# A change to a kernel

A Trainium2 kernel in raw Bass. Each change is traced through the code before it is run; then its result is given, and at the end why.

## The inputs

From the reference program:

~~~python
kernel_name = 'mk_seq_preln_d1_jaxref_r8_f87ca2'
~~~

The reference program's inputs, by name, type and shape:

~~~text
L0_attn_x: float32 [8, 256, 128]
L0_attn_W1q: float32 [128, 128]
L0_attn_b1q: float32 [128]
L0_attn_W2q: float32 [128, 128]
L0_attn_b2q: float32 [128]
L0_attn_W1k: float32 [128, 128]
L0_attn_b1k: float32 [128]
L0_attn_W2k: float32 [128, 128]
L0_attn_b2k: float32 [128]
L0_attn_W1v: float32 [128, 128]
L0_attn_b1v: float32 [128]
L0_attn_W2v: float32 [128, 128]
L0_attn_b2v: float32 [128]
L0_attn_ln_w: float32 [128]
L0_attn_ln_b: float32 [128]
L0_ffn_gamma_x: float32 [128]
L0_ffn_gamma_slot: float32 [128]
L0_ffn_slot_embeds: float32 [8, 64, 128]
L0_ffn_w1: float32 [128, 512]
L0_ffn_w2: float32 [512, 128]
~~~

## The kernel

This version passes the check below. Parts that the changes do not touch are left out, as marked.

~~~python
from contextlib import ExitStack
import concourse.bass as bass
from concourse import mybir
F32 = mybir.dt.float32
F32R = mybir.dt.float32r
ALU = mybir.AluOpType
ACT = mybir.ActivationFunctionType
AX = mybir.AxisListType
LN_EPS = 1e-5
RMS_EPS = 1e-12
HI, LO = 0, 1
ATTN, ROUTE, EXPERT = range(3)
def build(nc, x, W1q, b1q, W2q, b2q, W1k, b1k, W2k, b2k, W1v, b1v, W2v, b2v, ln_w, ln_b,
          gamma_x, gamma_slot, slot_embeds, w1, w2, out):
    B, T, C = x.shape
    P = 128
    NT = T // P
    E = slot_embeds.shape[0] * slot_embeds.shape[1]
    NE = E // P
    HID = w1.shape[1]
    NH = HID // P
    NG = 2
    GH = NH // NG
    assert C == P and NT == 2 and NE == 4 and NH == 4
    inv_scale = 1.0 / float((C * T) ** 0.5)
    SW = T + P
    X_GROUPS = [(0, 1), (1, 3), (3, 5), (5, B)]
# ... lines 28 to 30 left out
    with ctx:
        def sb(name, shape, dt=F32):
            return ctx.enter_context(nc.sbuf_tensor(name, [P] + list(shape), dt))
        def sem(name):
            return ctx.enter_context(nc.semaphore(name))
# ... lines 36 to 53 left out
        slotT_s = sb("slotT_s", [2, E], F32R)
        w1_raw = sb("w1_raw", [HID])
        w1_s = sb("w1_s", [2, HID], F32R)
        w2_raw = sb("w2_raw", [NH, C])
        w2_s = sb("w2_s", [2, NH, C], F32R)
        ident = sb("ident", [P])
        mask = sb("mask", [SW])
        minus_half = sb("minus_half", [B * NT])
        gelu_warm = sb("gelu_warm", [1])
        x_bst = sb("x_bst", [B, NT, 6])
        x_mv = sb("x_mv", [B, NT, 2])
        x_ve = sb("x_ve", [B * NT])
        x_rs = sb("x_rs", [B * NT])
# ... lines 67 to 86 left out
        z_cur = sb("z_cur", [NT, C])
        x1_all = sb("x1_all", [B, NT, C])
        z_all = sb("z_all", [B, NT, C])
        zT_all = sb("zT_all", [B, 2, T], F32R)
        slots_all = sb("slots_all", [B, 2, E], F32R)
        CT_all = sb("CT_all", [B, NE, T])
        ZC_all = sb("ZC_all", [B, NT])
        rZC_all = sb("rZC_all", [B, NT])
        z_st = sb("z_st", [NT, C])
        zT_st = sb("zT_st", [2, T], F32R)
        nmC = sb("nmC", [NT])
        nmD = sb("nmD", [NE])
        ZD = sb("ZD", [NE])
        rZD = sb("rZD", [NE])
        Cx = sb("Cx", [NT, E])
        Dx = sb("Dx", [NE, T])
        Dn = sb("Dn", [NE, T])
        D_sb = sb("D_sb", [NT, E])
        CT_st = sb("CT_st", [NE, T])
        h_f = sb("h_f", [NG, GH, E])
        h_hi = sb("h_hi", [NG, GH, E], F32R)
        h_lo = sb("h_lo", [NG, GH, E], F32R)
        PT_sb = sb("PT_sb", [E])
        P_sb = sb("P_sb", [NE, C])
        out_sb = sb("out_sb", [NT, C])
        ps = ctx.enter_context(nc.psum_tensor("ps", [P, 8, 512], F32))
        xT_ps = ps[:, 0, 0:T]
        hqk_ps = ps[:, 1, :].rearrange("p (m t) -> p m t", m=2)
        hv_ps = ps[:, 2, 0:T]
        qk_ps = ps[:, 3, :].rearrange("p (m t) -> p m t", m=2)
        v_ps = ps[:, 4, 0:NT * C].rearrange("p (t c) -> p t c", t=NT)
        s_ps = ps[:, 5, 0:SW]
        a_ps = ps[:, 6, 0:NT * C].rearrange("p (t c) -> p t c", t=NT)
        zT_ps = ps[:, 7, 0:T]
        slotT_ps = ps[:, 0, :]
        L_ps = ps[:, 1:3, :]
        LT_ps = ps[:, 3:5, :].rearrange("p k (e t) -> p (k e) t", e=2)
        D_ps = ps[:, 5:7, :]
        CT_ps = ps[:, 5:7, :].rearrange("p k (e t) -> p (k e) t", e=2)
        slots_ps = ps[:, 0, :]
        h_ps = [ps[:, 3:5, :], ps[:, 1:3, :]]
        PT_ps = ps[:, 7, :]
        P_ps = ps[:, 5, :].rearrange("p (e c) -> p e c", e=NE)
        out_ps = ps[:, 6, 0:NT * C].rearrange("p (t c) -> p t c", t=NT)
        ld_x = [sem(f"ld_x{g}") for g in range(len(X_GROUPS))]
        ld_W1, ld_W2, ld_b1, ld_b2, ld_rows, ld_slot, ld_w = (
            sem("ld_W1"), sem("ld_W2"), sem("ld_b1"), sem("ld_b2"), sem("ld_rows"), sem("ld_slot"),
            sem("ld_w"))
        ident_set, mask_set, half_set, gelu_warmed = (
            sem("ident_set"), sem("mask_set"), sem("half_set"), sem("gelu_warmed"))
# ... lines 137 to 148 left out
        xb_ready, x1_ready = sem("xb_ready"), sem("x1_ready")
        z_stats, z_moments, z_u_set, z_w_set, z_rstd, z_ready = (
            sem("z_stats"), sem("z_moments"), sem("z_u_set"), sem("z_w_set"), sem("z_rstd"), sem("z_ready"))
        x1_saved, z_saved = sem("x1_saved"), sem("z_saved")
        z_turned, zT_hi, zT_lo = sem("z_turned"), sem("zT_hi"), sem("zT_lo")
        z_staged, zT_staged = sem("z_staged"), sem("zT_staged")
        LT_mm, L_mm, D_max, C_max = sem("LT_mm"), sem("L_mm"), sem("D_max"), sem("C_max")
        D_exp, C_exp, ZD_inv, ZC_inv, Dn_ready = (
            sem("D_exp"), sem("C_exp"), sem("ZD_inv"), sem("ZC_inv"), sem("Dn_ready"))
        D_turned, D_ready, C_turned, CT_ready = sem("D_turned"), sem("D_ready"), sem("C_turned"), sem("CT_ready")
        slots_mm, slots_hi, slots_lo = sem("slots_mm"), sem("slots_hi"), sem("slots_lo")
        CT_staged = sem("CT_staged")
        h_mm, h_ready, h_hi_ready, h_lo_ready, PT_mm = (
            sem("h_mm"), sem("h_ready"), sem("h_hi_ready"), sem("h_lo_ready"), sem("PT_mm"))
        PT_ready, P_turned, P_ready, out_mm, out_ready = (
            sem("PT_ready"), sem("P_turned"), sem("P_ready"), sem("out_mm"), sem("out_ready"))
        out_stored = sem("out_stored")
        block = ctx.enter_context(nc.Block())
        SCHEDULE = [(ATTN, -1, 4), (ATTN, 4, B - 1), (ATTN, B - 1, B + 1), (ROUTE, -1, 0), (ATTN, B + 1, B + 2),
                    (ROUTE, 0, 1), (ATTN, B + 2, B + 3), (ROUTE, 1, 2), (ROUTE, 2, B - 2),
                    (ROUTE, B - 2, B - 1), (EXPERT, -1, 0), (ROUTE, B - 1, B), (EXPERT, 0, 2),
                    (EXPERT, 2, B - 1), (EXPERT, B - 1, B + 1)]
        LOOPS = [(ATTN, 4, B - 1), (ROUTE, 2, B - 2), (EXPERT, 2, B - 1)]
        def run(eng, phases, before):
            for part in SCHEDULE:
                phase, k0, k1 = part
                stages = phases[phase]
                if part in LOOPS:
                    before.get((phase, k0), lambda: None)()
                    if not stages:
                        continue
                    offsets = [o for o, _ in stages]
                    with eng.Fori(k0, k1) as k:
                        at = {o: in_register(eng, k + o, k0 + o, k1 - 1 + o) for o in range(min(offsets), max(offsets) + 2)}
                        for o, stage in stages:
                            stage(at[o], at[o + 1])
                else:
                    for k in range(k0, k1):
                        before.get((phase, k), lambda: None)()
                        for o, stage in stages:
                            if 0 <= k + o < B:
                                stage(k + o, k + o + 1)
        def in_register(eng, value, least, most):
            return eng.snap(eng.to_reg(value), min_val=least, max_val=most)
        def last_batch(b):
            return isinstance(b, int) and b == B - 1
        def freed(eng, semaphore, count):
            if not (isinstance(count, int) and count <= 0):
                eng.wait_ge(semaphore, count)
        def own_instruction(eng):
            eng.wait_ge(half_set, 1)
        @block.sync
        def _(sp):
# ... lines 202 to 215 left out
            def save_x1(b, n):
                own_instruction(sp)
                sp.wait_ge(x1_ready, n)
                sp.dma_start(x1_all[:, b], x1_cur[:, :, :]).then_inc(x1_saved, 16)
            def save_z(b, n):
                own_instruction(sp)
                sp.wait_ge(z_ready, n)
                sp.dma_start(z_all[:, b], z_cur[:, :, :]).then_inc(z_saved, 16)
            def stage_zT(b, n):
                own_instruction(sp)
                sp.wait_ge(zT_hi, n)
                sp.wait_ge(zT_lo, n)
                freed(sp, L_mm, b)
                sp.dma_start(zT_st[:, :, :].bitcast(F32), zT_all[:, b].bitcast(F32)).then_inc(zT_staged, 16)
            def stage_z(b, n):
                landed = 16 * n if isinstance(n, int) else in_register(sp, 16 * n, 16, 16 * B)
                own_instruction(sp)
                sp.wait_ge(z_saved, landed)
                freed(sp, slots_mm, b)
                sp.dma_start(z_st[:, :, :], z_all[:, b]).then_inc(z_staged, 16)
            def stage_CT(b, n):
                if last_batch(b):
                    return
                own_instruction(sp)
                sp.wait_ge(CT_ready, n)
                freed(sp, out_mm, b)
                sp.dma_start(CT_st[:, :, :], CT_all[:, b]).then_inc(CT_staged, 16)
            def store(b, n):
                own_instruction(sp)
                sp.wait_ge(out_ready, n)
                sp.dma_start(out_v[:, b], out_sb[:, :, :]).then_inc(out_stored, 16)
            run(sp, [[(-2, save_x1), (-2, save_z)], [(0, stage_z), (2, stage_zT)], [(0, stage_CT), (-1, store)]],
                {(ATTN, B - 1): lambda: stage_zT(0, 1)})
            sp.wait_ge(out_stored, 16 * B)
        @block.gpsimd
        def _(pool):
            nc.gpsimd.memset(minus_half[:, :], -0.5).then_inc(half_set, 1)
            nc.gpsimd.memset(ident[:, :], 0.0).then_inc(ident_set, 1)
            nc.gpsimd.memset(mask[:, :], inv_scale).then_inc(mask_set, 1)
            pool.wait_ge(ident_set, 1)
            nc.gpsimd.affine_select(out=ident[:, :], in_=ident[:, :], compare_op=ALU.not_equal, fill=1.0,
                                    base=0, pattern=[[-1, P]], channel_multiplier=1).then_inc(ident_set, 1)
            for row, b in ((b2v_row, b2v), (lnw_row, ln_w)):
                pool.dma_start(row[:, :], b.partition_broadcast(P)).then_inc(ld_rows, 16)
            def load_slots():
                pool.dma_start(slot_raw[:, :, :],
                               slot_embeds.rearrange("e t c -> (e t) c").rearrange("(k p) c -> p k c", p=P)
                               ).then_inc(ld_slot, 16)
                pool.dma_start(gx_col[:, :], gamma_x[:, None]).then_inc(ld_slot, 16)
                pool.dma_start(gs_col[:, :], gamma_slot[:, None]).then_inc(ld_slot, 16)
            def mask_triangles():
                pool.wait_ge(mask_set, 1)
                for c0 in (0, T):
                    tri = mask[:, c0:c0 + P]
                    nc.gpsimd.affine_select(out=tri, in_=tri, compare_op=ALU.is_ge, fill=0.0, base=0,
                                            pattern=[[1, P]], channel_multiplier=-1).then_inc(mask_set, 1)
            def x_rsqrt(g):
                b0, b1 = X_GROUPS[g]
                cols = slice(b0 * NT, b1 * NT)
                pool.wait_ge(half_set, 1)
                pool.wait_ge(x_moments, g + 1)
                nc.gpsimd.tensor_scalar(x_ve[:, cols], x_mv[:, b0:b1, :, 1].rearrange("p b t -> p (b t)"),
                                        LN_EPS, 1.0, ALU.add, ALU.mult).then_inc(x_eps, 1)
                pool.wait_ge(x_eps, g + 1)
                nc.gpsimd.tensor_tensor(x_rs[:, cols], x_ve[:, cols], minus_half[:, 0:(b1 - b0) * NT], ALU.pow
                                        ).then_inc(x_rstd, 1)
            def slot_rsqrt():
                pool.wait_ge(slot_ms_set, 1)
                nc.gpsimd.tensor_tensor(slot_r[:, :], slot_ms[:, :], minus_half[:, 0:NE], ALU.pow
                                        ).then_inc(slot_r_set, 1)
            def experts_rest(i, w_s, w_raw):
                pool.wait_ge(w_hi, i + 1)
                nc.gpsimd.tensor_tensor(w_s[:, LO], w_raw, w_s[:, HI].bitcast(F32), ALU.subtract).then_inc(w_lo, 1)
            def x_plus_bias(b, n):
                freed(pool, x1_ready, b)
                nc.gpsimd.tensor_tensor(xb[:, :, :], x_sb[:, b],
                                        lnb_row[:, :].unsqueeze(1).to_broadcast([P, NT, C]), ALU.add
                                        ).then_inc(xb_ready, 1)
            def a_rsqrt(b, n):
                own_instruction(pool)
                pool.wait_ge(a_moments, n)
                nc.gpsimd.tensor_scalar(a_ve[:, :], a_mv[:, :, 1], LN_EPS, 1.0, ALU.add, ALU.mult
                                        ).then_inc(a_eps, 1)
                pool.wait_ge(a_eps, n)
                freed(pool, x1_ready, b)
                nc.gpsimd.tensor_tensor(a_rs[:, :], a_ve[:, :], minus_half[:, 0:NT], ALU.pow).then_inc(a_rstd, 1)
            def z_rsqrt(b, n):
                pool.wait_ge(z_w_set, n)
                nc.gpsimd.tensor_tensor(z_rs[:, :], z_w[:, :], minus_half[:, 0:NT], ALU.pow).then_inc(z_rstd, 1)
            def z_normalise(b, n):
                landed = 16 * b if isinstance(b, int) else in_register(pool, 16 * b, 16, 16 * B)
                own_instruction(pool)
                pool.wait_ge(z_rstd, n)
                freed(pool, z_turned, b)
                freed(pool, z_saved, landed)
                for t in range(NT):
                    last = nc.gpsimd.tensor_scalar(z_cur[:, t], x1_cur[:, t], z_nm[:, t:t + 1], z_rs[:, t:t + 1],
                                                   ALU.add, ALU.mult)
                last.then_inc(z_ready, 1)
            def D_normalise(b, n):
                own_instruction(pool)
                pool.wait_ge(ZD_inv, n)
                freed(pool, D_turned, b)
                for e in range(NE):
                    last = nc.gpsimd.tensor_scalar(Dn[:, e], Dx[:, e], rZD[:, e:e + 1], 1.0, ALU.mult, ALU.mult)
                last.then_inc(Dn_ready, 1)
            def before_start():
                x_rsqrt(0)
                pool.dma_start(lnb_row[:, :], ln_b.partition_broadcast(P)).then_inc(ld_rows, 16)
            def before_0():
                x_rsqrt(1)
                mask_triangles()
            def before_1():
                pool.wait_ge(ld_rows, 48)
                load_slots()
                x_rsqrt(2)
            def before_2():
                experts_rest(0, w1_s, w1_raw[:, :])
            def before_3():
                x_rsqrt(3)
                slot_rsqrt()
            run(pool, [[(-1, x_plus_bias), (-2, z_rsqrt), (-2, z_normalise), (-1, a_rsqrt)],
                       [(1, D_normalise)], []],
                {(ATTN, -1): before_start, (ATTN, 0): before_0, (ATTN, 1): before_1, (ATTN, 2): before_2,
                 (ATTN, 3): before_3, (ATTN, B - 1): lambda: experts_rest(1, w2_s, w2_raw[:, :, :])})
        @block.scalar
        def _(act):
            act.wait_ge(half_set, 1)
            nc.scalar.activation(gelu_warm[:, :], minus_half[:, 0:1], ACT.Gelu).then_inc(gelu_warmed, 1)
            def x_group(g):
                act.wait_ge(ld_x[g], 16)
                act.wait_ge(x_rstd, g + 1)
                act.wait_ge(x_nb_set, g + 1)
            def x_normalise(b, n):
                freed(act, x_turned, b)
                for t in range(NT):
# ... lines 352 to 354 left out
                last.then_inc(xn_ready, 1)
            def hidden_qk(b, n):
                freed(act, v_mm, b)
                act.wait_ge(hid_mm, 2 * b + 1)
                for m in range(2):
                    nc.scalar.activation(hidT[:, m], hqk_ps[:, m], ACT.Gelu, bias=b1_col[:, m:m + 1]
                                         ).then_inc(hid_ready, 1)
            def hidden_v(b, n):
                act.wait_ge(hid_mm, 2 * b + 2)
                nc.scalar.activation(hidT[:, 2], hv_ps, ACT.Gelu, bias=b1_col[:, 2:3]).then_inc(hid_ready, 1)
            def xT_round(b, n):
                act.wait_ge(x_turned, n)
                freed(act, hid_mm, 2 * b)
                nc.scalar.copy(xT_s[:, HI], xT_ps).then_inc(xT_hi, 1)
            def qk(b, n):
                act.wait_ge(qk_mm, n)
                freed(act, s_mm, b)
                for m in range(2):
                    nc.scalar.activation(qkT[:, m], qk_ps[:, m], ACT.Identity, bias=b2_col[:, m:m + 1]
                                         ).then_inc(qk_ready, 1)
            def zT_round(b, n):
                act.wait_ge(z_turned, n)
                nc.scalar.copy(zT_all[:, b, HI], zT_ps).then_inc(zT_hi, 1)
            def round_experts():
                act.wait_ge(ld_w, 32)
                nc.scalar.copy(w1_s[:, HI], w1_raw[:, :]).then_inc(w_hi, 1)
                nc.scalar.copy(w2_s[:, HI], w2_raw[:, :, :]).then_inc(w_hi, 1)
            def slot_squares():
                act.wait_ge(ld_slot, 48)
                for e in range(NE):
                    nc.scalar.activation(slot_sq[:, e], slot_raw[:, e], ACT.Square,
                                         accum_out=slot_ss[:, e:e + 1]).then_inc(slot_sq_done, 1)
            def slot_round():
                act.wait_ge(slot_turned, 1)
                act.wait_ge(gg_set, 1)
                nc.scalar.activation(slotT_s[:, HI], slotT_ps, ACT.Identity, scale=gg_col[:, 0:1]
                                     ).then_inc(slotT_hi, 1)
            def D_back(b, n):
                act.wait_ge(D_turned, n)
                freed(act, slots_mm, b)
                nc.scalar.copy(D_sb[:, :, :], D_ps).then_inc(D_ready, 1)
            def exp_D(b, n):
                act.wait_ge(D_max, n)
                freed(act, Dn_ready, b)
                freed(act, ZD_inv, b)
                for e in range(NE):
                    last = nc.scalar.activation(Dx[:, e], LT_ps[:, e], ACT.Exp, bias=nmD[:, e:e + 1],
                                                accum_out=ZD[:, e:e + 1])
                last.then_inc(D_exp, 1)
            def slots_round(b, n):
                act.wait_ge(slots_mm, n)
                nc.scalar.activation(slots_all[:, b, HI], slots_ps, ACT.Identity, scale=gx_col[:, 0:1]
                                     ).then_inc(slots_hi, 1)
            def exp_C(b, n):
                act.wait_ge(C_max, n)
                freed(act, C_turned, b)
                for t in range(NT):
                    last = nc.scalar.activation(Cx[:, t], L_ps[:, t], ACT.Exp, bias=nmC[:, t:t + 1],
                                                accum_out=ZC_all[:, b, t:t + 1])
                last.then_inc(C_exp, 1)
            def gelu_group(g):
                def stage(b, n):
                    act.wait_ge(h_mm, NG * b + g + 1)
                    freed(act, h_lo_ready, NG * b + g - 1)
                    nc.scalar.activation(h_f[:, g], h_ps[g], ACT.Gelu).then_inc(h_ready, 1)
                    act.wait_ge(h_ready, NG * b + g + 1)
                    freed(act, PT_mm, NG * b + g - 1)
                    nc.scalar.copy(h_hi[:, g], h_f[:, g]).then_inc(h_hi_ready, 1)
                return stage
            def P_copy(b, n):
                act.wait_ge(P_turned, n)
                freed(act, out_mm, b)
                nc.scalar.copy(P_sb[:, :, :], P_ps).then_inc(P_ready, 1)
            def before_0():
                x_group(1)
                act.wait_ge(ld_b1, 48)
                act.wait_ge(ld_b2, 32)
            def before_2():
                slot_squares()
                x_group(2)
            run(act, [[(1, x_normalise), (-3, zT_round), (0, hidden_qk), (0, hidden_v), (1, xT_round), (0, qk)],
                      [(0, D_back), (1, exp_D), (0, slots_round), (1, exp_C)],
                      [(1, gelu_group(0)), (1, gelu_group(1)), (0, P_copy)]],
                {(ATTN, -1): lambda: x_group(0), (ATTN, 0): before_0, (ATTN, 1): round_experts, (ATTN, 2): before_2,
                 (ATTN, 4): lambda: x_group(3), (ATTN, B - 1): slot_round})
        @block.vector
        def _(dve):
            def x_moments_of(g):
                b0, b1 = X_GROUPS[g]
                dve.wait_ge(ld_x[g], 16)
                for b in range(b0, b1):
                    for t in range(NT):
                        last = nc.vector.bn_stats(x_bst[:, b, t], x_sb[:, b, t])
                last.then_inc(x_stats, 1)
                dve.wait_ge(x_stats, g + 1)
                for b in range(b0, b1):
                    for t in range(NT):
                        last = nc.vector.bn_aggr(x_mv[:, b, t], x_bst[:, b, t])
                last.then_inc(x_moments, 1)
            def x_bias(g):
                b0, b1 = X_GROUPS[g]
                cols = slice(b0 * NT, b1 * NT)
                dve.wait_ge(x_moments, g + 1)
                dve.wait_ge(x_rstd, g + 1)
                nc.vector.scalar_tensor_tensor(out=x_nb[:, cols],
                                               in0=x_mv[:, b0:b1, :, 0].rearrange("p b t -> p (b t)"), scalar=-1.0,
                                               in1=x_rs[:, cols], op0=ALU.mult, op1=ALU.mult).then_inc(x_nb_set, 1)
            def split_W1():
                dve.wait_ge(ld_W1, 48)
                nc.vector.tensor_copy(W1_s[:, :, HI], W1_raw[:, :, :]).then_inc(W1_split, 1)
                dve.wait_ge(W1_split, 1)
                nc.vector.tensor_tensor(W1_s[:, :, LO], W1_raw[:, :, :], W1_s[:, :, HI].bitcast(F32),
                                        ALU.subtract).then_inc(W1_split, 1)
            def slot_mean_square():
                dve.wait_ge(slot_sq_done, NE)
                nc.vector.tensor_scalar(slot_ms[:, :], slot_ss[:, :], 1.0 / C, RMS_EPS ** 2 / C,
                                        ALU.mult, ALU.max).then_inc(slot_ms_set, 1)
                dve.wait_ge(ld_slot, 48)
                nc.vector.tensor_tensor(gg_col[:, :], gx_col[:, :], gs_col[:, :], ALU.mult).then_inc(gg_set, 1)
            def slot_normalise():
                dve.wait_ge(slot_r_set, 1)
                for e in range(NE):
                    last = nc.vector.tensor_scalar(slot_n[:, e], slot_raw[:, e], slot_r[:, e:e + 1], None, ALU.mult)
                last.then_inc(slot_n_set, 1)
            def slot_rest():
                dve.wait_ge(slotT_hi, 1)
                nc.vector.scalar_tensor_tensor(out=slotT_s[:, LO], in0=slotT_ps, scalar=gg_col[:, 0:1],
                                               in1=slotT_s[:, HI].bitcast(F32), op0=ALU.mult, op1=ALU.subtract
                                               ).then_inc(slotT_lo, 1)
            def xT_rest(b, n):
                dve.wait_ge(xT_hi, n)
                freed(dve, hid_mm, 2 * b)
                nc.vector.tensor_tensor(xT_s[:, LO], xT_ps, xT_s[:, HI].bitcast(F32), ALU.subtract
                                        ).then_inc(xT_lo, 1)
# ... lines 489 to 494 left out
            def mask_scores(b, n):
                dve.wait_ge(s_mm, n)
                freed(dve, a_mm, b)
                nc.vector.tensor_tensor(sT[:, :], s_ps, mask[:, :], ALU.mult).then_inc(s_ready, 1)
            def a_sums(b, n):
                dve.wait_ge(a_mm, n)
                for t in range(NT):
                    last = nc.vector.bn_stats(a_bst[:, t], a_ps[:, t])
                last.then_inc(a_stats, 1)
# ... lines 504 to 526 left out
            def z_sums(b, n):
                dve.wait_ge(x1_ready, n)
                for t in range(NT):
                    last = nc.vector.bn_stats(z_bst[:, t], x1_cur[:, t])
                last.then_inc(z_stats, 1)
            def z_variance(b, n):
                own_instruction(dve)
                dve.wait_ge(z_stats, n)
# ... lines 535 to 543 left out
                nc.vector.tensor_tensor(z_w[:, :], z_mv[:, :, 1], z_u[:, :], ALU.max).then_inc(z_w_set, 1)
            def zT_rest(b, n):
                dve.wait_ge(zT_hi, n)
                nc.vector.tensor_tensor(zT_all[:, b, LO], zT_ps, zT_all[:, b, HI].bitcast(F32), ALU.subtract
                                        ).then_inc(zT_lo, 1)
            def max_D(b, n):
                dve.wait_ge(LT_mm, n)
                freed(dve, D_exp, b)
                nc.vector.tensor_reduce(nmD[:, :], LT_ps, AX.X, ALU.max, negate=True).then_inc(D_max, 1)
            def max_C(b, n):
                dve.wait_ge(L_mm, n)
                freed(dve, C_exp, b)
                nc.vector.tensor_reduce(nmC[:, :], L_ps, AX.X, ALU.max, negate=True).then_inc(C_max, 1)
            def invert_ZD(b, n):
                dve.wait_ge(D_exp, n)
                freed(dve, Dn_ready, b)
                nc.vector.reciprocal(rZD[:, :], ZD[:, :]).then_inc(ZD_inv, 1)
            def CT_copy(b, n):
                dve.wait_ge(C_turned, n)
                nc.vector.tensor_copy(CT_all[:, b], CT_ps).then_inc(CT_ready, 1)
                nc.vector.reciprocal(rZC_all[:, b], ZC_all[:, b]).then_inc(ZC_inv, 1)
            def slots_rest(b, n):
                dve.wait_ge(slots_hi, n)
                nc.vector.scalar_tensor_tensor(out=slots_all[:, b, LO], in0=slots_ps, scalar=gx_col[:, 0:1],
                                               in1=slots_all[:, b, HI].bitcast(F32), op0=ALU.mult,
                                               op1=ALU.subtract).then_inc(slots_lo, 1)
            def h_rest(g):
                def stage(b, n):
                    dve.wait_ge(h_hi_ready, NG * b + g + 1)
                    freed(dve, PT_mm, NG * b + g - 1)
                    nc.vector.tensor_tensor(h_lo[:, g], h_f[:, g], h_hi[:, g].bitcast(F32), ALU.subtract
                                            ).then_inc(h_lo_ready, 1)
                return stage
            def PT_copy(b, n):
                dve.wait_ge(PT_mm, NG * b + NG)
                freed(dve, P_turned, b)
                nc.vector.tensor_copy(PT_sb[:, :], PT_ps).then_inc(PT_ready, 1)
            def finish(b, n):
                dve.wait_ge(out_mm, n)
                dve.wait_ge(ZC_inv, n)
                dve.wait_ge(x1_saved, 16 * n)
                freed(dve, out_stored, 16 * b)
                for t in range(NT):
                    last = nc.vector.scalar_tensor_tensor(out=out_sb[:, t], in0=out_ps[:, t],
                                                          scalar=rZC_all[:, b, t:t + 1], in1=x1_all[:, b, t],
                                                          op0=ALU.mult, op1=ALU.add)
                last.then_inc(out_ready, 1)
            def before_start():
                x_moments_of(0)
                x_bias(0)
                x_moments_of(1)
                split_W1()
            def before_0():
                x_bias(1)
                x_moments_of(2)
                dve.wait_ge(ld_rows, 48)
            def before_2():
                x_bias(2)
                x_moments_of(3)
                slot_mean_square()
            run(dve, [[(-1, mask_scores), (-2, residual), (-3, zT_rest), (-2, z_sums), (-2, z_variance), (-1, a_sums),
                       (1, xT_rest), (-1, a_centre), (0, v_bias)],
                      [(1, max_D), (1, max_C), (1, invert_ZD), (0, CT_copy), (0, slots_rest)],
                      [(1, h_rest(0)), (0, PT_copy), (1, h_rest(1)), (-1, finish)]],
                {(ATTN, -1): before_start, (ATTN, 0): before_0,
                 (ATTN, 1): lambda: dve.wait_ge(mask_set, 3), (ATTN, 2): before_2,
                 (ATTN, 3): lambda: x_bias(3), (ATTN, 4): slot_normalise,
                 (ATTN, B - 1): slot_rest})
        @block.tensor
        def _(pe):
            def three_pass(dst, stationary, moving, start, stop):
                nc.tensor.matmul(dst, stationary(HI), moving(HI), start=start, stop=False)
                nc.tensor.matmul(dst, stationary(HI), moving(LO), start=False, stop=False)
                return nc.tensor.matmul(dst, stationary(LO), moving(HI), start=False, stop=stop)
            def turn_x(b, n):
                pe.wait_ge(xn_ready, n)
                freed(pe, xT_hi, b)
                freed(pe, xT_lo, b)
                for t in range(NT):
                    last = nc.tensor.transpose(xT_ps[:, t * P:(t + 1) * P], xn[:, t], ident[:, :])
                last.then_inc(x_turned, 1)
            def hidden(b, n):
                pe.wait_ge(xT_hi, n)
                pe.wait_ge(xT_lo, n)
# ... lines 628 to 653 left out
            def attend(b, n):
# ... lines 655 to 658 left out
                nc.tensor.matmul(a_ps[:, 1], sT[:, P:T], v_sb[:, 0], start=True, stop=False)
                nc.tensor.matmul(a_ps[:, 1], sT[:, T:SW], v_sb[:, 1], start=False, stop=True).then_inc(a_mm, 1)
            def turn_z(b, n):
                pe.wait_ge(z_ready, n)
                freed(pe, zT_hi, b)
# ... lines 664 to 671 left out
                for e in range(NE):
                    last = nc.tensor.transpose(slotT_ps[:, e * P:(e + 1) * P], slot_n[:, e], ident[:, :])
                last.then_inc(slot_turned, 1)
            def logits_T(b, n):
                pe.wait_ge(zT_hi, n)
                pe.wait_ge(zT_lo, n)
                freed(pe, D_exp, b)
                for e in range(NE):
                    last = three_pass(LT_ps[:, e], lambda s: slotT_s[:, s, e * P:(e + 1) * P],
                                      lambda s: zT_all[:, b, s], True, True)
                last.then_inc(LT_mm, 1)
            def logits(b, n):
                pe.wait_ge(zT_staged, 16 * n)
                freed(pe, C_exp, b)
                for t in range(NT):
                    last = three_pass(L_ps[:, t], lambda s: zT_st[:, s, t * P:(t + 1) * P],
                                      lambda s: slotT_s[:, s], True, True)
                last.then_inc(L_mm, 1)
            def turn_D(b, n):
                pe.wait_ge(Dn_ready, n)
                freed(pe, CT_ready, b)
                for t in range(NT):
                    for e in range(NE):
                        last = nc.tensor.transpose(D_ps[:, t, e * P:(e + 1) * P], Dn[:, e, t * P:(t + 1) * P],
                                                   ident[:, :])
                last.then_inc(D_turned, 1)
            def turn_C(b, n):
                pe.wait_ge(C_exp, n)
                pe.wait_ge(D_ready, n)
                for e in range(NE):
                    for t in range(NT):
                        last = nc.tensor.transpose(CT_ps[:, e, t * P:(t + 1) * P], Cx[:, t, e * P:(e + 1) * P],
                                                   ident[:, :])
                last.then_inc(C_turned, 1)
            def slots(b, n):
                pe.wait_ge(D_ready, n)
                pe.wait_ge(z_staged, 16 * n)
                freed(pe, slots_lo, b)
                for t in range(NT):
                    last = nc.tensor.matmul(slots_ps, z_st[:, t], D_sb[:, t], start=(t == 0), stop=(t == NT - 1))
                last.then_inc(slots_mm, 1)
            def expert_hidden(g):
                def stage(b, n):
                    pe.wait_ge(slots_hi, n)
                    pe.wait_ge(slots_lo, n)
                    freed(pe, h_ready, NG * b + g - 1)
                    for j in range(GH):
                        m = g * GH + j
                        last = three_pass(h_ps[g][:, j], lambda s: w1_s[:, s, m * P:(m + 1) * P],
                                          lambda s: slots_all[:, b, s], True, True)
                    last.then_inc(h_mm, 1)
                return stage
            def expert_out(g):
                def stage(b, n):
                    pe.wait_ge(h_hi_ready, NG * b + g + 1)
                    pe.wait_ge(h_lo_ready, NG * b + g + 1)
                    if g == 0:
                        freed(pe, PT_ready, b)
                    for j in range(GH):
                        m = g * GH + j
                        last = three_pass(PT_ps, lambda s: w2_s[:, s, m],
                                          lambda s: (h_hi, h_lo)[s][:, g, j], m == 0, m == NH - 1)
                    last.then_inc(PT_mm, 1)
                return stage
            def turn_P(b, n):
                pe.wait_ge(PT_ready, n)
                freed(pe, P_ready, b)
                for e in range(NE):
                    last = nc.tensor.transpose(P_ps[:, e], PT_sb[:, e * P:(e + 1) * P], ident[:, :])
                last.then_inc(P_turned, 1)
            def combine(b, n):
                pe.wait_ge(P_ready, n)
                CT = CT_st
                if last_batch(b):
                    CT = CT_all[:, b]
# ... lines 747 to 749 left out
                for t in range(NT):
                    for e in range(NE):
                        last = nc.tensor.matmul(out_ps[:, t], CT[:, e, t * P:(t + 1) * P], P_sb[:, e],
                                                start=(e == 0), stop=(e == NE - 1))
                last.then_inc(out_mm, 1)
            def weights_in():
                pe.wait_ge(W1_split, 2)
            def attention_left_1_to_4():
                pe.wait_ge(slotT_lo, 1)
                pe.wait_ge(hid_ready, 3 * B)
                pe.wait_ge(qk_ready, 2 * B)
                pe.wait_ge(v_ready, B)
            def attention_left_the_rest():
                pe.wait_ge(s_ready, B)
                pe.wait_ge(ac_ready, B)
            def routing_left_1_to_4():
                pe.wait_ge(C_exp, B)
                pe.wait_ge(D_exp, B)
                pe.wait_ge(w_lo, 2)
            def routing_left_the_rest():
                pe.wait_ge(CT_ready, B)
                pe.wait_ge(zT_lo, B)
            run(pe, [[(-1, scores), (-3, turn_z), (0, hidden), (-1, attend), (1, turn_x), (0, project)],
                     [(1, logits_T), (0, turn_D), (1, logits), (0, slots), (0, turn_C)],
                     [(1, expert_hidden(0)), (0, expert_out(0)), (1, expert_hidden(1)), (0, expert_out(1)),
                      (-1, combine), (0, turn_P)]],
                {(ATTN, -1): lambda: pe.wait_ge(ident_set, 2), (ATTN, 0): weights_in,
                 (ATTN, B - 1): turn_slots, (ROUTE, -1): attention_left_1_to_4,
                 (ROUTE, 0): attention_left_the_rest, (EXPERT, -1): routing_left_1_to_4,
                 (EXPERT, 0): routing_left_the_rest})
_INS = ['L0_attn_x', 'L0_attn_W1q', 'L0_attn_b1q', 'L0_attn_W2q', 'L0_attn_b2q', 'L0_attn_W1k', 'L0_attn_b1k',
        'L0_attn_W2k', 'L0_attn_b2k', 'L0_attn_W1v', 'L0_attn_b1v', 'L0_attn_W2v', 'L0_attn_b2v', 'L0_attn_ln_w',
        'L0_attn_ln_b', 'L0_ffn_gamma_x', 'L0_ffn_gamma_slot', 'L0_ffn_slot_embeds', 'L0_ffn_w1', 'L0_ffn_w2']
_OUTS = [((8, 256, 128), 'float32')]
def kernel(**inputs):
# ... lines 785 to 790 left out
    for name in _INS:
        a = _np.ascontiguousarray(inputs[name])
        arrays[f"in_{name}_dram"] = a
        args.append(nc.dram_tensor(f"in_{name}_dram", a.shape, _mybir.dt.from_np(a.dtype), kind="ExternalInput").ap())
    for i, (shape, dtype) in enumerate(_OUTS):
        dt = _mybir.dt.from_np(_np.dtype(dtype))
        args.append(nc.dram_tensor(f"out_{i}_dram", shape, dt, kind="ExternalOutput").ap())
# ... lines 798 to 802 left out
~~~

## The check

Each version is built for the chip and then run in the instruction-level simulator with its race detector on. The run must end, and the outputs must be finite and agree with the reference within bounds. A version can fail by a data race, a semaphore race, a deadlock, NaN or inf, wrong values, a read of memory that it has not written, or a refusal by the build. The simulator fills memory that was never written with NaN and refuses most reads of bytes that still belong to an earlier tile.

## Change 1, to the kernel above

~~~diff
--- before.py
+++ after.py
@@ -57,6 +57,7 @@
         w2_raw = sb("w2_raw", [NH, C])
         w2_s = sb("w2_s", [2, NH, C], F32R)
         ident = sb("ident", [P])
+        ones = sb("ones", [P], F32R)
         mask = sb("mask", [SW])
         minus_half = sb("minus_half", [B * NT])
         gelu_warm = sb("gelu_warm", [1])
@@ -90,15 +91,16 @@
         zT_all = sb("zT_all", [B, 2, T], F32R)
         slots_all = sb("slots_all", [B, 2, E], F32R)
         CT_all = sb("CT_all", [B, NE, T])
-        ZC_all = sb("ZC_all", [B, NT])
-        rZC_all = sb("rZC_all", [B, NT])
         z_st = sb("z_st", [NT, C])
         zT_st = sb("zT_st", [2, T], F32R)
         nmC = sb("nmC", [NT])
         nmD = sb("nmD", [NE])
         ZD = sb("ZD", [NE])
         rZD = sb("rZD", [NE])
-        Cx = sb("Cx", [NT, E])
+        nmC_s = sb("nmC_s", [2, NT], F32R)
+        C_diag = sb("C_diag", [2, NT, P], F32R)
+        nmC_cols = sb("nmC_cols", [T])
+        C_arg = sb("C_arg", [NE, T])
         Dx = sb("Dx", [NE, T])
         Dn = sb("Dn", [NE, T])
         D_sb = sb("D_sb", [NT, E])
@@ -107,7 +109,8 @@
         h_hi = sb("h_hi", [NG, GH, E], F32R)
         h_lo = sb("h_lo", [NG, GH, E], F32R)
         PT_sb = sb("PT_sb", [E])
-        P_sb = sb("P_sb", [NE, C])
+        P_sb = sb("P_sb", [NE, C + 1])
+        rZC = sb("rZC", [NT])
         out_sb = sb("out_sb", [NT, C])
         ps = ctx.enter_context(nc.psum_tensor("ps", [P, 8, 512], F32))
         xT_ps = ps[:, 0, 0:T]
@@ -122,12 +125,12 @@
         L_ps = ps[:, 1:3, :]
         LT_ps = ps[:, 3:5, :].rearrange("p k (e t) -> p (k e) t", e=2)
         D_ps = ps[:, 5:7, :]
-        CT_ps = ps[:, 5:7, :].rearrange("p k (e t) -> p (k e) t", e=2)
         slots_ps = ps[:, 0, :]
+        nmC_ps = ps[:, 5, 0:T]
         h_ps = [ps[:, 3:5, :], ps[:, 1:3, :]]
         PT_ps = ps[:, 7, :]
         P_ps = ps[:, 5, :].rearrange("p (e c) -> p e c", e=NE)
-        out_ps = ps[:, 6, 0:NT * C].rearrange("p (t c) -> p t c", t=NT)
+        out_ps = ps[:, 6, 0:NT * (C + 1)].rearrange("p (t c) -> p t c", t=NT)
         ld_x = [sem(f"ld_x{g}") for g in range(len(X_GROUPS))]
         ld_W1, ld_W2, ld_b1, ld_b2, ld_rows, ld_slot, ld_w = (
             sem("ld_W1"), sem("ld_W2"), sem("ld_b1"), sem("ld_b2"), sem("ld_rows"), sem("ld_slot"),
@@ -152,23 +155,25 @@
         x1_saved, z_saved = sem("x1_saved"), sem("z_saved")
         z_turned, zT_hi, zT_lo = sem("z_turned"), sem("zT_hi"), sem("zT_lo")
         z_staged, zT_staged = sem("z_staged"), sem("zT_staged")
-        LT_mm, L_mm, D_max, C_max = sem("LT_mm"), sem("L_mm"), sem("D_max"), sem("C_max")
-        D_exp, C_exp, ZD_inv, ZC_inv, Dn_ready = (
-            sem("D_exp"), sem("C_exp"), sem("ZD_inv"), sem("ZC_inv"), sem("Dn_ready"))
-        D_turned, D_ready, C_turned, CT_ready = sem("D_turned"), sem("D_ready"), sem("C_turned"), sem("CT_ready")
+        LT_mm, D_max, D_exp, L_mm, C_max = sem("LT_mm"), sem("D_max"), sem("D_exp"), sem("L_mm"), sem("C_max")
+        C_max_hi, C_max_lo, C_diag_set, C_spread, C_cols_set = (
+            sem("C_max_hi"), sem("C_max_lo"), sem("C_diag_set"), sem("C_spread"), sem("C_cols_set"))
+        C_arg_ready, CT_ready = sem("C_arg_ready"), sem("CT_ready")
+        ZD_inv, Dn_ready, D_turned, D_ready = sem("ZD_inv"), sem("Dn_ready"), sem("D_turned"), sem("D_ready")
         slots_mm, slots_hi, slots_lo = sem("slots_mm"), sem("slots_hi"), sem("slots_lo")
         CT_staged = sem("CT_staged")
         h_mm, h_ready, h_hi_ready, h_lo_ready, PT_mm = (
             sem("h_mm"), sem("h_ready"), sem("h_hi_ready"), sem("h_lo_ready"), sem("PT_mm"))
-        PT_ready, P_turned, P_ready, out_mm, out_ready = (
-            sem("PT_ready"), sem("P_turned"), sem("P_ready"), sem("out_mm"), sem("out_ready"))
+        ones_set, P_ones_set = sem("ones_set"), sem("P_ones_set")
+        PT_ready, P_turned, P_ready, out_mm, ZC_inv, out_ready = (
+            sem("PT_ready"), sem("P_turned"), sem("P_ready"), sem("out_mm"), sem("ZC_inv"), sem("out_ready"))
         out_stored = sem("out_stored")
         block = ctx.enter_context(nc.Block())
         SCHEDULE = [(ATTN, -1, 4), (ATTN, 4, B - 1), (ATTN, B - 1, B + 1), (ROUTE, -1, 0), (ATTN, B + 1, B + 2),
-                    (ROUTE, 0, 1), (ATTN, B + 2, B + 3), (ROUTE, 1, 2), (ROUTE, 2, B - 2),
-                    (ROUTE, B - 2, B - 1), (EXPERT, -1, 0), (ROUTE, B - 1, B), (EXPERT, 0, 2),
+                    (ROUTE, 0, 1), (ATTN, B + 2, B + 3), (ROUTE, 1, 3), (ROUTE, 3, B - 2), (ROUTE, B - 2, B),
+                    (EXPERT, -1, 0), (ROUTE, B, B + 1), (EXPERT, 0, 1), (ROUTE, B + 1, B + 2), (EXPERT, 1, 2),
                     (EXPERT, 2, B - 1), (EXPERT, B - 1, B + 1)]
-        LOOPS = [(ATTN, 4, B - 1), (ROUTE, 2, B - 2), (EXPERT, 2, B - 1)]
+        LOOPS = [(ATTN, 4, B - 1), (ROUTE, 3, B - 2), (EXPERT, 2, B - 1)]
         def run(eng, phases, before):
             for part in SCHEDULE:
                 phase, k0, k1 = part
@@ -244,7 +249,7 @@
                 own_instruction(sp)
                 sp.wait_ge(out_ready, n)
                 sp.dma_start(out_v[:, b], out_sb[:, :, :]).then_inc(out_stored, 16)
-            run(sp, [[(-2, save_x1), (-2, save_z)], [(0, stage_z), (2, stage_zT)], [(0, stage_CT), (-1, store)]],
+            run(sp, [[(-2, save_x1), (-2, save_z)], [(-1, stage_z), (2, stage_zT)], [(0, stage_CT), (-1, store)]],
                 {(ATTN, B - 1): lambda: stage_zT(0, 1)})
             sp.wait_ge(out_stored, 16 * B)
         @block.gpsimd
@@ -263,6 +268,9 @@
                                ).then_inc(ld_slot, 16)
                 pool.dma_start(gx_col[:, :], gamma_x[:, None]).then_inc(ld_slot, 16)
                 pool.dma_start(gs_col[:, :], gamma_slot[:, None]).then_inc(ld_slot, 16)
+            def set_ones():
+                nc.gpsimd.memset(ones[:, :].bitcast(F32), 1.0).then_inc(ones_set, 1)
+                nc.gpsimd.memset(P_sb[:, :, C:C + 1], 1.0).then_inc(P_ones_set, 1)
             def mask_triangles():
                 pool.wait_ge(mask_set, 1)
                 for c0 in (0, T):
@@ -312,6 +320,15 @@
                     last = nc.gpsimd.tensor_scalar(z_cur[:, t], x1_cur[:, t], z_nm[:, t:t + 1], z_rs[:, t:t + 1],
                                                    ALU.add, ALU.mult)
                 last.then_inc(z_ready, 1)
+            def C_diagonals(b, n):
+                own_instruction(pool)
+                pool.wait_ge(C_max_lo, n)
+                freed(pool, C_spread, b)
+                for s in (HI, LO):
+                    for t in range(NT):
+                        last = nc.gpsimd.tensor_scalar(C_diag[:, s, t], ident[:, :],
+                                                       nmC_s[:, s, t:t + 1].bitcast(F32), 1.0, ALU.mult, ALU.mult)
+                last.then_inc(C_diag_set, 1)
             def D_normalise(b, n):
                 own_instruction(pool)
                 pool.wait_ge(ZD_inv, n)
@@ -330,12 +347,13 @@
                 load_slots()
                 x_rsqrt(2)
             def before_2():
+                set_ones()
                 experts_rest(0, w1_s, w1_raw[:, :])
             def before_3():
                 x_rsqrt(3)
                 slot_rsqrt()
             run(pool, [[(-1, x_plus_bias), (-2, z_rsqrt), (-2, z_normalise), (-1, a_rsqrt)],
-                       [(1, D_normalise)], []],
+                       [(0, D_normalise), (1, C_diagonals)], []],
                 {(ATTN, -1): before_start, (ATTN, 0): before_0, (ATTN, 1): before_1, (ATTN, 2): before_2,
                  (ATTN, 3): before_3, (ATTN, B - 1): lambda: experts_rest(1, w2_s, w2_raw[:, :, :])})
         @block.scalar
@@ -406,12 +424,8 @@
                 nc.scalar.activation(slots_all[:, b, HI], slots_ps, ACT.Identity, scale=gx_col[:, 0:1]
                                      ).then_inc(slots_hi, 1)
             def exp_C(b, n):
-                act.wait_ge(C_max, n)
-                freed(act, C_turned, b)
-                for t in range(NT):
-                    last = nc.scalar.activation(Cx[:, t], L_ps[:, t], ACT.Exp, bias=nmC[:, t:t + 1],
-                                                accum_out=ZC_all[:, b, t:t + 1])
-                last.then_inc(C_exp, 1)
+                act.wait_ge(C_arg_ready, n)
+                nc.scalar.activation(CT_all[:, b], C_arg[:, :, :], ACT.Exp).then_inc(CT_ready, 1)
             def gelu_group(g):
                 def stage(b, n):
                     act.wait_ge(h_mm, NG * b + g + 1)
@@ -424,7 +438,7 @@
             def P_copy(b, n):
                 act.wait_ge(P_turned, n)
                 freed(act, out_mm, b)
-                nc.scalar.copy(P_sb[:, :, :], P_ps).then_inc(P_ready, 1)
+                nc.scalar.copy(P_sb[:, :, 0:C], P_ps).then_inc(P_ready, 1)
             def before_0():
                 x_group(1)
                 act.wait_ge(ld_b1, 48)
@@ -432,8 +446,8 @@
             def before_2():
                 slot_squares()
                 x_group(2)
-            run(act, [[(1, x_normalise), (-3, zT_round), (0, hidden_qk), (0, hidden_v), (1, xT_round), (0, qk)],
-                      [(0, D_back), (1, exp_D), (0, slots_round), (1, exp_C)],
+            run(act, [[(1, x_normalise), (0, hidden_qk), (0, hidden_v), (-3, zT_round), (1, xT_round), (0, qk)],
+                      [(0, exp_D), (-2, slots_round), (0, exp_C), (-1, D_back)],
                       [(1, gelu_group(0)), (1, gelu_group(1)), (0, P_copy)]],
                 {(ATTN, -1): lambda: x_group(0), (ATTN, 0): before_0, (ATTN, 1): round_experts, (ATTN, 2): before_2,
                  (ATTN, 4): lambda: x_group(3), (ATTN, B - 1): slot_round})
@@ -552,16 +566,25 @@
                 nc.vector.tensor_reduce(nmD[:, :], LT_ps, AX.X, ALU.max, negate=True).then_inc(D_max, 1)
             def max_C(b, n):
                 dve.wait_ge(L_mm, n)
-                freed(dve, C_exp, b)
                 nc.vector.tensor_reduce(nmC[:, :], L_ps, AX.X, ALU.max, negate=True).then_inc(C_max, 1)
+                dve.wait_ge(C_max, n)
+                freed(dve, C_diag_set, b)
+                nc.vector.tensor_copy(nmC_s[:, HI], nmC[:, :]).then_inc(C_max_hi, 1)
+                dve.wait_ge(C_max_hi, n)
+                nc.vector.tensor_tensor(nmC_s[:, LO], nmC[:, :], nmC_s[:, HI].bitcast(F32), ALU.subtract
+                                        ).then_inc(C_max_lo, 1)
+            def subtract_max_C(b, n):
+                dve.wait_ge(C_spread, n)
+                nc.vector.tensor_copy(nmC_cols[:, :], nmC_ps).then_inc(C_cols_set, 1)
+                dve.wait_ge(C_cols_set, n)
+                dve.wait_ge(LT_mm, n)
+                freed(dve, CT_ready, b)
+                nc.vector.tensor_tensor(C_arg[:, :, :], LT_ps, nmC_cols[:, :].unsqueeze(1).to_broadcast([P, NE, T]), ALU.add
+                                        ).then_inc(C_arg_ready, 1)
             def invert_ZD(b, n):
                 dve.wait_ge(D_exp, n)
                 freed(dve, Dn_ready, b)
                 nc.vector.reciprocal(rZD[:, :], ZD[:, :]).then_inc(ZD_inv, 1)
-            def CT_copy(b, n):
-                dve.wait_ge(C_turned, n)
-                nc.vector.tensor_copy(CT_all[:, b], CT_ps).then_inc(CT_ready, 1)
-                nc.vector.reciprocal(rZC_all[:, b], ZC_all[:, b]).then_inc(ZC_inv, 1)
             def slots_rest(b, n):
                 dve.wait_ge(slots_hi, n)
                 nc.vector.scalar_tensor_tensor(out=slots_all[:, b, LO], in0=slots_ps, scalar=gx_col[:, 0:1],
@@ -580,12 +603,13 @@
                 nc.vector.tensor_copy(PT_sb[:, :], PT_ps).then_inc(PT_ready, 1)
             def finish(b, n):
                 dve.wait_ge(out_mm, n)
+                nc.vector.reciprocal(rZC[:, :], out_ps[:, :, C]).then_inc(ZC_inv, 1)
+                dve.wait_ge(x1_saved, 16 * n)
                 dve.wait_ge(ZC_inv, n)
-                dve.wait_ge(x1_saved, 16 * n)
                 freed(dve, out_stored, 16 * b)
                 for t in range(NT):
-                    last = nc.vector.scalar_tensor_tensor(out=out_sb[:, t], in0=out_ps[:, t],
-                                                          scalar=rZC_all[:, b, t:t + 1], in1=x1_all[:, b, t],
+                    last = nc.vector.scalar_tensor_tensor(out=out_sb[:, t], in0=out_ps[:, t, 0:C],
+                                                          scalar=rZC[:, t:t + 1], in1=x1_all[:, b, t],
                                                           op0=ALU.mult, op1=ALU.add)
                 last.then_inc(out_ready, 1)
             def before_start():
@@ -601,9 +625,9 @@
                 x_bias(2)
                 x_moments_of(3)
                 slot_mean_square()
-            run(dve, [[(-1, mask_scores), (-2, residual), (-3, zT_rest), (-2, z_sums), (-2, z_variance), (-1, a_sums),
+            run(dve, [[(-1, mask_scores), (-2, residual), (-2, z_sums), (-2, z_variance), (-1, a_sums), (-3, zT_rest),
                        (1, xT_rest), (-1, a_centre), (0, v_bias)],
-                      [(1, max_D), (1, max_C), (1, invert_ZD), (0, CT_copy), (0, slots_rest)],
+                      [(0, subtract_max_C), (0, invert_ZD), (1, max_C), (-2, slots_rest), (1, max_D)],
                       [(1, h_rest(0)), (0, PT_copy), (1, h_rest(1)), (-1, finish)]],
                 {(ATTN, -1): before_start, (ATTN, 0): before_0,
                  (ATTN, 1): lambda: dve.wait_ge(mask_set, 3), (ATTN, 2): before_2,
@@ -676,33 +700,34 @@
                 pe.wait_ge(zT_hi, n)
                 pe.wait_ge(zT_lo, n)
                 freed(pe, D_exp, b)
+                freed(pe, C_arg_ready, b)
                 for e in range(NE):
                     last = three_pass(LT_ps[:, e], lambda s: slotT_s[:, s, e * P:(e + 1) * P],
                                       lambda s: zT_all[:, b, s], True, True)
                 last.then_inc(LT_mm, 1)
             def logits(b, n):
                 pe.wait_ge(zT_staged, 16 * n)
-                freed(pe, C_exp, b)
+                freed(pe, C_max, b)
                 for t in range(NT):
                     last = three_pass(L_ps[:, t], lambda s: zT_st[:, s, t * P:(t + 1) * P],
                                       lambda s: slotT_s[:, s], True, True)
                 last.then_inc(L_mm, 1)
+            def spread_max_C(b, n):
+                pe.wait_ge(C_diag_set, n)
+                freed(pe, D_ready, b - 1)
+                for s in (HI, LO):
+                    last = nc.tensor.matmul(nmC_ps, ones[:, :], C_diag[:, s].rearrange("p t c -> p (t c)"),
+                                            start=(s == HI), stop=(s == LO))
+                last.then_inc(C_spread, 1)
             def turn_D(b, n):
                 pe.wait_ge(Dn_ready, n)
-                freed(pe, CT_ready, b)
+                freed(pe, D_ready, b)
+                pe.wait_ge(C_cols_set, min(n + 1, B) if isinstance(n, int) else n + 1)
                 for t in range(NT):
                     for e in range(NE):
                         last = nc.tensor.transpose(D_ps[:, t, e * P:(e + 1) * P], Dn[:, e, t * P:(t + 1) * P],
                                                    ident[:, :])
                 last.then_inc(D_turned, 1)
-            def turn_C(b, n):
-                pe.wait_ge(C_exp, n)
-                pe.wait_ge(D_ready, n)
-                for e in range(NE):
-                    for t in range(NT):
-                        last = nc.tensor.transpose(CT_ps[:, e, t * P:(t + 1) * P], Cx[:, t, e * P:(e + 1) * P],
-                                                   ident[:, :])
-                last.then_inc(C_turned, 1)
             def slots(b, n):
                 pe.wait_ge(D_ready, n)
                 pe.wait_ge(z_staged, 16 * n)
@@ -755,6 +780,7 @@
             def weights_in():
                 pe.wait_ge(W1_split, 2)
             def attention_left_1_to_4():
+                pe.wait_ge(ones_set, 1)
                 pe.wait_ge(slotT_lo, 1)
                 pe.wait_ge(hid_ready, 3 * B)
                 pe.wait_ge(qk_ready, 2 * B)
@@ -763,14 +789,16 @@
                 pe.wait_ge(s_ready, B)
                 pe.wait_ge(ac_ready, B)
             def routing_left_1_to_4():
-                pe.wait_ge(C_exp, B)
+                pe.wait_ge(C_max, B)
                 pe.wait_ge(D_exp, B)
+                pe.wait_ge(C_arg_ready, B)
                 pe.wait_ge(w_lo, 2)
             def routing_left_the_rest():
-                pe.wait_ge(CT_ready, B)
+                pe.wait_ge(D_ready, B)
+                pe.wait_ge(P_ones_set, 1)
                 pe.wait_ge(zT_lo, B)
-            run(pe, [[(-1, scores), (-3, turn_z), (0, hidden), (-1, attend), (1, turn_x), (0, project)],
-                     [(1, logits_T), (0, turn_D), (1, logits), (0, slots), (0, turn_C)],
+            run(pe, [[(-1, scores), (0, hidden), (-3, turn_z), (-1, attend), (1, turn_x), (0, project)],
+                     [(0, spread_max_C), (1, logits), (-1, turn_D), (1, logits_T), (-1, slots)],
                      [(1, expert_hidden(0)), (0, expert_out(0)), (1, expert_hidden(1)), (0, expert_out(1)),
                       (-1, combine), (0, turn_P)]],
                 {(ATTN, -1): lambda: pe.wait_ge(ident_set, 2), (ATTN, 0): weights_in,
~~~

### Trace

**Step 1. Hunks in order.**
- New SBUF `ones` [P], F32R.
- `ZC_all`, `rZC_all`, `Cx` removed. `nmC_s` (F32R), `C_diag` (F32R), `nmC_cols`, `C_arg` added.
- `P_sb` widened to C+1 = 129 columns. `rZC` added.
- PSUM: `CT_ps` removed, `nmC_ps` = bank 5 columns 0:256, `out_ps` = bank 6, 258 columns.
- New semaphores. `C_exp` and `C_turned` removed.
- SCHEDULE: ROUTE runs k = -1..9, its loop covers k = 3..5.
- SP: `stage_z` offset becomes -1.
- Pool: `set_ones`, `C_diagonals`, new offsets.
- ACT: `exp_C` writes `CT_all` from `C_arg`. `P_copy` writes 0:C. Stages reordered.
- DVE: `max_C` extended, `subtract_max_C` new, `CT_copy` gone, `finish` inverts column C.
- PE: `spread_max_C` new, `turn_C` gone, waits changed, stages reordered.

**Step 2. Coverage.** B = 8. ROUTE offsets span -2..2. In the loop, b+offset runs from 1 to 7, all valid. k = -1..9 covers offset 1 (b = 0..7) and offset -2 (k = 2..9). `stage_zT` covers b = 1..7, and b = 0 comes from the `before` hook.

**Step 3. Operand legality.**
- `out_ps[:, t]` has 129 columns, 258 in total, under 512.
- `spread_max_C`: N = 256, both operands F32R.
- `C_diag` and `nmC_s` are written under their F32R type.
- `ones` is different: `memset(ones[:, :].bitcast(F32), 1.0)` writes as F32, and the matmul reads `ones[:, :]` as F32R. The Trainium skill does not say whether the build demands an F32R producer. This stays an open build risk. The value 1.0 is exact either way.
- `subtract_max_C` and `finish` each take one PSUM tensor input.
- GpSimd touches no PSUM.

**Step 4. Deadlock in ROUTE?** Per k the orders are:
- PE: spread(k), logits(k+1), turn_D(k-1), logits_T(k+1), slots(k-1).
- DVE: subtract(k), invert_ZD(k), max_C(k+1), slots_rest(k-2), max_D(k+1).
- ACT: exp_D(k), slots_round(k-2), exp_C(k), D_back(k-1).
- Pool: D_normalise(k), C_diagonals(k+1).

At k = -1: logits(0), max_C(0), C_diagonals(0), logits_T(0), max_D(0) all resolve.
At k = 0: spread(0) → subtract(0) → exp_C(0). logits_T(1) needs `D_exp`≥1 and `C_arg_ready`≥1, both from k = 0 stages that do not depend on it.
At k = 3: turn_D(2) waits `C_cols_set`≥4, given by subtract(3) after spread(3). D_normalise(3) waits `D_turned`≥3, given by that turn_D(2), which precedes spread(4). slots(2) needs `slots_lo`≥2 from slots_rest(1) at DVE k = 3, after max_C(4), whose `freed(C_diag_set, 4)` came at Pool k = 2.
At k = 8: turn_D(7) waits min(9, 8) = 8.
EXPERT -1: expert_hidden(0)(0) needs only ROUTE ≤ 7. expert_hidden(0)(7) at EXPERT 6 follows ROUTE 9. No cycle appears.

**Step 5. Bank 5 and 6 sharing.** spread(b) writes bank 5 after `D_ready`≥b-1, so D_back(b-2) has finished with turn_D(b-2)'s output. turn_D(k-1) waits for the copy out of `nmC_ps`(k). spread(b+1) against the copy of subtract(b): turn_D(b-1) waited `C_cols_set`≥b+1. For b = 0, logits_T(1) waited `C_arg_ready`≥1, which follows the `C_cols_set` wait. spread(0) sits after `attention_left_the_rest`. turn_P in EXPERT 0 follows `pe.wait_ge(D_ready, B)`. These accesses are ordered.

**Step 6. Banks 3–4: can ACT and DVE read together?** Previously `max_D` → `D_max` → `exp_D`, then nothing else read `LT_ps`. Now `subtract_max_C(b)` reads `LT_ps` with these waits only:
- `C_spread`≥n, `C_cols_set`≥n, `LT_mm`≥n, `CT_ready`≥b.

There is no wait on `D_exp`≥n. On DVE that wait comes one stage later, in `invert_ZD`. `exp_D(b)` on ACT starts after `D_max`≥n, `Dn_ready`≥b, `ZD_inv`≥b, with no wait on `C_arg_ready`. For b = 0: max_D(0) ends, ACT begins four Exp passes over banks 3 and 4, and DVE's next stage copies `nmC_cols` once spread(0) lands, then reads all of banks 3–4 on all partitions. `C_spread`≥1 passes through PE waits that include no `D_exp`≥1. For b = 3, `CT_ready`≥3 orders only exp_D(2) and earlier. So for every batch, ScalarE and VectorE read the same bank × quadrant with nothing ordering them. The Trainium skill, "PSUM — Partial Sum Buffer", states that two engines on one bank × quadrant collide even when both read, and that guards must go by bank. In the printed lines of the earlier version every ACT/DVE pair on a bank is serialised (for example by `xT_hi`, `slots_hi`, `slotT_hi`, `D_max`). This pair is not.

**Step 7. Removed waits.**
- `freed(dve, C_exp, b)` guarded `nmC`. Its readers are now DVE's own. The write of max_C(b+1) follows the LO op of max_C(b) through `L_mm` ← PE's spread(b) ← `C_diag_set` ← `C_max_lo`.
- `nmC_cols` rewrite in subtract(b+1) against the add in subtract(b): `C_spread`≥b+2 follows logits_T(b+1)'s wait on `C_arg_ready`≥b+1.
- `C_arg` is freed by `CT_ready`≥b, and `C_diag` by `C_spread`≥b.
- `L_ps` is freed by `C_max`.
- `routing_left_the_rest` lost `CT_ready`≥B. The last batch reads `CT_all[:, 7]` after `P_ready`≥8, an ACT increment that comes after exp_C(7) on a FIFO queue. Lines 747–749 of `combine` are left out.
- `rZC` rewrite in finish(b+1): depends on `out_mm`≥b+2 and a probable `out_ready` wait in those left-out lines, so it cannot be settled here.

**Step 8. First writers.** `ones` is set before `ones_set`≥1 at ROUTE -1. `P_sb[:, :, C]` is set before `P_ones_set`≥1 at EXPERT 0. `ident` on Pool: written by Pool's `affine_select`, which PE waited on (`ident_set`≥2) upstream of `C_max_lo`.

**Step 9. ATTN reorder.** turn_z, zT_round and zT_rest keep their semaphore chains. zT_rest(k-3) now follows a_sums(k-1), and attend(k-1) follows turn_z(k-3), which needs only earlier-trip frees. stage_zT(k+2) at ROUTE k waits on `zT_lo`, produced by ATTN 10 at the latest before ROUTE 5. The remaining lines of turn_z and attend are left out.

**Step 10. Values.** ones·diag(nm) gives column t = nmC[t] with HI+LO accumulation (start only on HI). exp(LT + nmC) is Cᵀ, and the ones column yields Z per token. The result matches the earlier formula.

**Step 11. Weighing.** The F32R read of an F32-written `ones` would be met first, at build, but no printed line or rule decides it. The unordered ScalarE/VectorE reads of banks 3–4 in `exp_D` and `subtract_max_C` are shown by the code for every batch, first at b = 0. The uncertainty is whether the detector flags a read–read bank conflict. If it does not, the rest appears to be ordered and the version would pass. The forecast is a PSUM bank conflict reported as a data race.

Verdict before the run: it fails with a data race (chance of passing: 33 in 100).

### Result

The version failed with a data race.

~~~text
PsumBankConflict: PSUM bank conflict (core 0): DVE READ(ps) and the earlier Activation READ(ps) both use PSUM bank 3, partitions 0-31, and nothing orders them: the earlier instruction is Activation instruction #81 and engine DVE is only synchronized with Activation instructions through #79.
Prior Instruction I-739 : ACT Activation out=[dt.float32@Dx_set+256:[[1024, 128], [1, 256]], dt.float32@ZD_set+1:[[4, 128], [1, 1]]] in=[dt.float32@ps_set+1792:[[4096, 128], [1, 256]], dt.float32@nmD_set+1:[[4, 128], [1, 1]], 1, 0] func=ActivationFunctionType.Exp 
Current Instruction I-1309 : DVE TensorTensor wait:S[LT_mm]>=1 out=[dt.float32@C_arg_set:[[1024, 128], [1, 1024]]] in=[dt.float32@ps_set+1536:[[4096, 128], [1, 1024]], dt.float32@nmC_cols_set:[[256, 128], [0, 4], [1, 256]]] op=AluOpType.add  update:S[C_arg_ready]++1
~~~

## Trying a fix

Step 6 found this fault. Activation #81 in the message is an Exp of `exp_D`, reading `ps` bank 3; the DVE TensorTensor is `subtract_max_C`'s add, synchronized only through #79. It needs `D_exp`, whose increment follows all four Exp reads.

~~~diff
--- before.py
+++ after.py
@@ -578,4 +578,5 @@
                 nc.vector.tensor_copy(nmC_cols[:, :], nmC_ps).then_inc(C_cols_set, 1)
                 dve.wait_ge(C_cols_set, n)
+                dve.wait_ge(D_exp, n)
                 dve.wait_ge(LT_mm, n)
                 freed(dve, CT_ready, b)
~~~

`D_exp` at n orders the add after every Exp pass of the batch, and the next `exp_D` waits for a `D_max` that follows the add on VectorE. No cycle arises: `exp_D(b)` needs only `max_D(b)`, `invert_ZD(b-1)` and `D_normalise(b-1)`, all ahead of this wait. The remaining risk is a second race that the first one hid, likely around the left-out lines of `combine` or the `ATTN` reorder. A pass is likely. Chance of passing: 86 in 100.

The patched version passed the check.

The run confirms the cure: the add now starts after all four Exp passes, and no second fault showed; it was not run on a chip. The forecast's "needs only" omits `exp_D`'s place behind `exp_C(b-1)` and `D_back(b-2)` on ScalarE, both also ahead of the wait. Given up is any overlap of the add with the Exp passes. The `LT_mm` wait beside the new one adds nothing: the new wait implies it, and `max_D(b)` had already waited for the same count earlier on VectorE.

## Why change 1 failed

The rule comes from the Trainium skill, "PSUM — Partial Sum Buffer": two engines on one bank × quadrant collide even when both only read. In the kernel before the change, VectorE's only read of `LT_ps` was `max_D`, and `act.wait_ge(D_max, n)` placed `exp_D` after it. A chip could be harmed as well: the same page reports `PSUM_COLLISION`, status 1004 and wrong read data when such reads overlap (not run here).

The trace in hindsight. Step 6 decided it, with the right pair, banks 3–4 and batch 0. Its "DVE's next stage" is loose: `SCHEDULE` puts the ATTN trip k = 9 between `max_D(0)` and `subtract_max_C(0)`, but nothing in its printed lines waits for `exp_D(0)`.

The result settles step 11's doubt: the detector flags a read–read bank conflict. It also settles step 3's doubt: the build accepted the F32R matmul read of `ones` written through `.bitcast(F32)`. The patched version keeps those lines and passes the check; on the chip it is not run.

Step 7's remark on the `rZC` rewrite rested on the left-out lines of `combine`; its remark on `CT_all[:, 7]` rests on the printed `pe.wait_ge(P_ready, n)`. Step 9 rested partly on left-out lines of `turn_z` and `attend`. The patched version met no objection to these places in the simulator.

To carry over. When a change adds a ScalarE or VectorE access, a read included, to a PSUM bank × quadrant that the other engine also accesses, check that semaphore waits, directly or through a chain, order the two against each other, even where they use different columns of the bank. Both waiting on the producing matmul chain does not order them.
